# Retiming the ELU and final-layer epilogue steps across the Scalar, Vector and Tensor engines of a hand-synchronised graph kernel

A Trainium2 kernel in raw Bass, reviewed for correctness before it was run.

## The reference

~~~python
import numpy as np
import jax
import jax.numpy as jnp
def _softmax(x, axis=-1):
    return jax.nn.softmax(x, axis=axis)
def _gelu(x):
    return jax.nn.gelu(x, approximate=True)
def _silu(x):
    return jax.nn.silu(x)
def _sigmoid(x):
    return jax.nn.sigmoid(x)
def _layernorm(x, axis=-1, eps=1e-05):
    m = jnp.mean(x, axis=axis, keepdims=True)
    v = jnp.var(x, axis=axis, keepdims=True)
    return (x - m) / jnp.sqrt(v + eps)
def _scatter_add(tgt, idx, src, axis=0):
    return tgt.at[idx].add(src)
def _segment_sum(src, seg, n):
    return jax.ops.segment_sum(src, seg, n)
kernel_name = 'mk_adj_preln_d2_adj_r2_030b0f'
def setup_inputs(seed: int=0):
    np.random.seed(seed)
    _w = jnp.asarray
    def _rec_inputs():
        import jax
        import jax.numpy as jnp
        _gk = jax.random.key(seed)
        x = -0.0005207 + 1.001 * jax.random.normal(jax.random.fold_in(_gk, 1), (4096, 128), jnp.float32)
        _a = jax.random.bernoulli(jax.random.fold_in(_gk, 2), 0.000488281, (4096, 4096))
        _a = jnp.logical_or(_a, jnp.swapaxes(_a, -1, -2))
        _a = jnp.logical_or(_a, jnp.eye(4096, dtype=bool))
        _af = _a.astype(jnp.float32)
        _af = _af * jax.random.uniform(jax.random.fold_in(_gk, 3), (4096, 4096), jnp.float32, 0.05, 1)
        adj = _af
        return (x, adj)
    x, adj = _rec_inputs()
    def _L0_gnn_setup():
        import jax, jax.numpy as jnp
        import numpy as np
        IN_DIM = 128
        OUT_DIM = 128
        N = 8192
        key = jax.random.key(seed)
        k_x, k_adj, k_w, k_b = jax.random.split(key, 4)
        x = jax.random.normal(k_x, (N, IN_DIM), dtype=jnp.float32)
        adj = jax.random.uniform(k_adj, (N, N), dtype=jnp.float32)
        bound = 1.0 / np.sqrt(2 * IN_DIM)
        W = jax.random.uniform(k_w, (OUT_DIM, 2 * IN_DIM), dtype=jnp.float32, minval=-bound, maxval=bound)
        b = jax.random.uniform(k_b, (OUT_DIM,), dtype=jnp.float32, minval=-bound, maxval=bound)
        return {'x': x, 'adj': adj, 'W': W, 'b': b}
    _L0_gnn_all = _L0_gnn_setup()
    _L0_gnn_in = {k: v for k, v in _L0_gnn_all.items() if k in ('W', 'b')}
    del _L0_gnn_all
    def _L1_gnn_setup():
        import jax, jax.numpy as jnp
        import numpy as np
        N, D_IN, D_HID, D_OUT, K = (5000, 128, 128, 128, 3)
        def cheb_conv(x, L, W, b):
            Tx0 = x
            out = Tx0 @ W[0]
            Tx1 = L @ x
            out = out + Tx1 @ W[1]
            for k in range(2, W.shape[0]):
                Tx2 = 2.0 * (L @ Tx1) - Tx0
                out = out + Tx2 @ W[k]
                Tx0, Tx1 = (Tx1, Tx2)
            return out + b
        key = jax.random.key(seed)
        ks = jax.random.split(key, 4)
        x = jax.random.normal(ks[0], (N, D_IN), dtype=jnp.float32)
        L = jax.random.normal(ks[1], (N, N), dtype=jnp.float32) / jnp.sqrt(jnp.float32(N))
        W0 = jax.random.normal(ks[2], (K, D_IN, D_HID), dtype=jnp.float32) / jnp.sqrt(jnp.float32(D_IN))
        b0 = jnp.zeros((D_HID,), dtype=jnp.float32)
        W1 = jax.random.normal(ks[3], (K, D_HID, D_OUT), dtype=jnp.float32) / jnp.sqrt(jnp.float32(D_HID))
        b1 = jnp.zeros((D_OUT,), dtype=jnp.float32)
        return {'x': x, 'L': L, 'W0': W0, 'b0': b0, 'W1': W1, 'b1': b1}
    _L1_gnn_all = _L1_gnn_setup()
    _L1_gnn_in = {k: v for k, v in _L1_gnn_all.items() if k in ('W0', 'b0', 'W1', 'b1')}
    del _L1_gnn_all
    return {'x': x, 'adj': adj, 'L0_gnn_W': _L0_gnn_in['W'], 'L0_gnn_b': _L0_gnn_in['b'], 'L1_gnn_W0': _L1_gnn_in['W0'], 'L1_gnn_b0': _L1_gnn_in['b0'], 'L1_gnn_W1': _L1_gnn_in['W1'], 'L1_gnn_b1': _L1_gnn_in['b1']}
def reference(x, adj, L0_gnn_W, L0_gnn_b, L1_gnn_W0, L1_gnn_b0, L1_gnn_W1, L1_gnn_b1):
    import jax
    import jax.numpy as jnp
    def _L0_gnn_ref(x, adj, W, b):
        import jax, jax.numpy as jnp
        import numpy as np
        IN_DIM = 128
        OUT_DIM = 128
        N = 8192
        h_N = jnp.matmul(adj, x)
        h_cat = jnp.concatenate([x, h_N], axis=-1)
        out = jnp.maximum(jnp.einsum('nd,od->no', h_cat, W) + b, 0.0)
        return out
    def _L1_gnn_ref(x, L, W0, b0, W1, b1):
        import jax, jax.numpy as jnp
        import numpy as np
        N, D_IN, D_HID, D_OUT, K = (5000, 128, 128, 128, 3)
        def cheb_conv(x, L, W, b):
            Tx0 = x
            out = Tx0 @ W[0]
            Tx1 = L @ x
            out = out + Tx1 @ W[1]
            for k in range(2, W.shape[0]):
                Tx2 = 2.0 * (L @ Tx1) - Tx0
                out = out + Tx2 @ W[k]
                Tx0, Tx1 = (Tx1, Tx2)
            return out + b
        h = jax.nn.elu(cheb_conv(x, L, W0, b0))
        h = jax.nn.elu(cheb_conv(h, L, W1, b1))
        return h
    h = jnp.maximum(_layernorm(x, axis=-1), 0.0)
    x = x + _L0_gnn_ref(h, adj, L0_gnn_W, L0_gnn_b)
    h = jnp.maximum(_layernorm(x, axis=-1), 0.0)
    x = x + _L1_gnn_ref(h, adj, L1_gnn_W0, L1_gnn_b0, L1_gnn_W1, L1_gnn_b1)
    return x
_drawn_inputs = setup_inputs
def setup_inputs(seed=0):
    import zlib
    import numpy as np
    out = dict(_drawn_inputs(seed))
    spreads = {'L1_gnn_b0': (0.0, 0.649), 'L1_gnn_b1': (0.0, 0.8)}
    factors = {}
    for name, (base, spread) in spreads.items():
        noise = np.random.default_rng([zlib.crc32(name.encode()), seed]).standard_normal(out[name].shape)
        drawn = base * np.exp(spread * noise) if base else spread * noise
        out[name] = jnp.asarray(drawn.astype(out[name].dtype))
    for name, factor in factors.items():
        out[name] = (out[name] * factor).astype(out[name].dtype)
    return out
~~~

## The kernel before

This version passed the check below.

~~~python
from contextlib import ExitStack
import concourse.bass as bass
from concourse import mybir
F32 = mybir.dt.float32
F32R = mybir.dt.float32r
ALU = mybir.AluOpType
ACT = mybir.ActivationFunctionType
P = 128
N = 4096
BLOCKS = N // P
PANEL = 1024
PANELS = N // PANEL
TILES = BLOCKS
KEPT = 15
KEPT_TILES = 2
LOADED = TILES - KEPT_TILES
GROUP = 512
GROUPS = N // GROUP
PAIRS = LOADED // 2
RAW_SLOTS = 5
SPLIT_SLOTS = 4
EPS = 1e-5
DIRECT_UNTIL = 28
DIRECT = (4,13,22)
LAG = 2
STAGGER = {"LN": 10, "MID": 12, "ELU": 12, "LAST": 12}
AFTER = ["LN", "MID", "ELU", "MID", "LAST"]
W_SELF, W_NEIGH = 0, 1
W_ZERO = {0: 2, 1: 5}
W_ONE = {0: 3, 1: 6}
W_TWO = {0: 4, 1: 7}
WEIGHTS = 8
def forward(product, first):
    return first if product == 0 else product % 2 == 1
def tile_at(product, first, i):
    return i if forward(product, first) else TILES - 1 - i
def panel_at(product, step):
    return step if product % 2 == 0 else (3 * step + 3) & 3
def half_at(product, g):
    return g if product % 2 == 0 else 1 - g
def slot_at(product, n, slots):
    return n % slots if product % 2 == 0 else slots - 1 - n % slots
def direct(product, first, i):
    return product == 0 and (i < DIRECT_UNTIL and i % 4 < 2 if first else i in DIRECT)
def loaded_number(i):
    return i if i < KEPT else i - KEPT_TILES
def place_of(q):
    return q if q < KEPT else q + KEPT_TILES
def pair_place(product, panel, g, again=0):
    if product < 0:
        return 2 * panel + g
    if product == 0:
        return GROUPS + 4 * panel + 2 * again + g
    return 3 * GROUPS + GROUPS * (product - 1) + 2 * panel + g
def build(nc, x, adj_pairs, adj_kept, w0t, w1, w2, b0, b1, b2, out):
    with ExitStack() as ctx:
        def sb(name, shape, dt=F32):
            return ctx.enter_context(nc.sbuf_tensor(name, shape, dt))
        def sem(name):
            return ctx.enter_context(nc.semaphore(name))
        s_hi = [sb(f"s_hi{i}", [P, N], F32R) for i in range(2)]
        s_lo = [sb(f"s_lo{i}", [P, N], F32R) for i in range(2)]
        rest = sb("rest", [P, N])
        xres = sb("xres", [P, N])
        raw = sb("raw", [P, RAW_SLOTS, 2 * PANEL])
        kept = sb("kept", [P, PANELS * KEPT_TILES * PANEL])
        a_hi = sb("a_hi", [P, SPLIT_SLOTS, PANEL], F32R)
        a_lo = sb("a_lo", [P, SPLIT_SLOTS, PANEL], F32R)
        w_hi = sb("w_hi", [P, WEIGHTS, P], F32R)
        w_lo = sb("w_lo", [P, WEIGHTS, P], F32R)
        pair_hi = sb("pair_hi", [P, GROUP], F32R)
        pair_lo = sb("pair_lo", [P, GROUP], F32R)
        pre = sb("pre", [P, GROUP])
        expo = sb("expo", [P, GROUP])
        act_out = sb("act_out", [P, GROUP])
        opening = [act_out, pre]
        ident = sb("ident", [P, P])
        bias0 = sb("bias0", [P, P])
        bias_col = sb("bias_col", [P, 2])
        plain = sb("plain", [P, len(DIRECT) * P])
        eps = sb("eps", [P, 1])
        warm = sb("warm", [P, 1])
        stats = sb("stats", [P, BLOCKS, 6])
        meanvar = sb("meanvar", [P, BLOCKS, 2])
        std = sb("std", [P, BLOCKS])
        rstd = sb("rstd", [P, BLOCKS])
        shift = sb("shift", [P, BLOCKS])
        sums = ctx.enter_context(nc.psum_tensor("sums", [P, 2 * PANEL], F32))
        small_a = [ctx.enter_context(nc.psum_tensor(f"small_a{i}", [P, GROUP], F32)) for i in range(2)]
        small_b = [ctx.enter_context(nc.psum_tensor(f"small_b{i}", [P, GROUP], F32)) for i in range(2)]
        x_loaded = [sem(f"x_loaded{i}") for i in range(GROUPS)]
        w_loaded = sem("w_loaded")
        bias_loaded = sem("bias_loaded")
        raw_loaded = [sem(f"raw_loaded{i}") for i in range(RAW_SLOTS)]
        kept_loaded = sem("kept_loaded")
        zeros_ready = sem("zeros_ready")
        ident_ready = sem("ident_ready")
        eps_ready = sem("eps_ready")
        w_sub = sem("w_sub")
        w_made = sem("w_made")
        w_hi_ready = sem("w_hi_ready")
        w_lo_ready = sem("w_lo_ready")
        hi_ready = sem("hi_ready")
        lo_ready = sem("lo_ready")
        tile_used = sem("tile_used")
        pair_hi_ready = sem("pair_hi_ready")
        pair_lo_ready = sem("pair_lo_ready")
        pair_used = sem("pair_used")
        stat_hi_ready = sem("stat_hi_ready")
        stat_lo_ready = sem("stat_lo_ready")
        rest_ready = sem("rest_ready")
        plain_ready = sem("plain_ready")
        pre_ready = sem("pre_ready")
        res_ready = sem("res_ready")
        stats_ready = sem("stats_ready")
        meanvar_ready = sem("meanvar_ready")
        std_ready = sem("std_ready")
        rstd_ready = sem("rstd_ready")
        shift_ready = sem("shift_ready")
        neg_ready = sem("neg_ready")
        expo_ready = sem("expo_ready")
        norm_ready = sem("norm_ready")
        elu_ready = sem("elu_ready")
        turned = sem("turned")
        out_ready = sem("out_ready")
        stored = sem("stored")
        def used(product, step, i):
            return (product * PANELS + step) * TILES + i + 1
        def splits(product, step, i):
            if product == 0 and isinstance(step, int) and step == 0:
                return sum(not direct(0, True, n) for n in range(i + 1))
            if product:
                return (used(product, step, i) - SPLIT_SLOTS * product - DIRECT_UNTIL // 2
                        - (PANELS - 1) * len(DIRECT))
            return (TILES - len(DIRECT)) * step + (i + 1 - sum(n <= i for n in DIRECT)
                                                   - DIRECT_UNTIL // 2 + len(DIRECT))
        def splits_before(product):
            return splits(product - 1, PANELS - 1, TILES - 1)
        def loads(product, step, q):
            return (PAIRS // RAW_SLOTS * PANELS - 1) * product + PAIRS // RAW_SLOTS * step + q // RAW_SLOTS + 1
        def stat(product, k):
            return (product + 1) * GROUPS + k + 1
        rest_count = stat
        def norms(product, k):
            return (product + 1) * GROUPS + k + 1
        def elus(product, k):
            return 1 + (GROUPS if product == 4 else 0) + k + 1
        def residuals(k):
            return 1 + k + 1
        def turns(product, k):
            return {-1: 0, 0: 1, 2: 2, 4: 3}[product] * GROUPS + k + 1
        def cols(product, step, g):
            return bass.ds(panel_at(product, step) * PANEL + half_at(product, g) * GROUP, GROUP)
        def sum_cols(step, half):
            return bass.ds((step % 2) * PANEL + half * GROUP, GROUP)
        def blk(b):
            return slice(b * P, (b + 1) * P)
        def source(product, first, step, i):
            t = tile_at(product, first, i)
            if KEPT <= t < KEPT + KEPT_TILES:
                return kept[:, bass.ds((panel_at(product, step) * KEPT_TILES + t - KEPT) * PANEL, PANEL)]
            half = loaded_number(t) % 2
            return raw[:, slot_at(product, loaded_number(i) // 2, RAW_SLOTS), half * PANEL:(half + 1) * PANEL]
        def conv(product):
            return 0 if product < 3 else 1
        block = ctx.enter_context(nc.Block())
        @block.sync
        def _(sp):
            def load(product, first, step, q):
                if q >= RAW_SLOTS:
                    before = [place_of(2 * (q - RAW_SLOTS) + n) for n in range(2)]
                    if any(direct(product, first, i) for i in before):
                        sp.wait_ge(tile_used, used(product, step, before[1]))
                    elif product and first and before[1] < SPLIT_SLOTS:
                        sp.wait_ge(lo_ready, splits_before(product))
                    else:
                        sp.wait_ge(lo_ready, splits(product, step, before[1]))
                elif not first:
                    before = place_of(2 * (q + PAIRS - RAW_SLOTS) + 1)
                    if product == 0:
                        sp.wait_ge(tile_used, used(product, step - 1, before))
                    else:
                        sp.wait_ge(lo_ready, splits(product, step - 1, before))
                pair = q if forward(product, first) else PAIRS - 1 - q
                slot = slot_at(product, q, RAW_SLOTS)
                sp.dma_start(raw[:, slot, :], adj_pairs[bass.ds(panel_at(product, step) * PAIRS + pair, 1), :, :]
                             ).then_inc(raw_loaded[slot], 16)
            def load_kept(first, step):
                if not first:
                    sp.wait_ge(kept_loaded, 16 * step)
                sp.dma_start(kept[:, bass.ds(step * KEPT_TILES * PANEL, KEPT_TILES * PANEL)],
                             adj_kept[bass.ds(step, 1), :, :]).then_inc(kept_loaded, 16)
            def load_x(k):
                sp.dma_start(xres[:, k * GROUP:(k + 1) * GROUP],
                             x[:, k * GROUP:(k + 1) * GROUP]).then_inc(x_loaded[k], 16)
            def store(step):
                for g in range(2):
                    sp.wait_ge(out_ready, 2 * step + g + 1)
                    where = bass.ds(step * PANEL + g * GROUP, GROUP)
                    sp.dma_start(out[:, where], xres[:, where]).then_inc(stored, 16)
            def panel_loads(product, first, step):
                for q in range(RAW_SLOTS if product and first else 0, PAIRS):
                    load(product, first, step, q)
                    if product == 0 and first and q % 2 == 0 and q // 2 + 2 < GROUPS:
                        load_x(q // 2 + 2)
                    if product == 0 and q == KEPT // 2 - RAW_SLOTS:
                        load_kept(first, step)
                    if product == 4 and not first and q == PAIRS - 2:
                        store(step - 1)
            load_x(0)
            load_x(1)
            for product in range(5):
                panel_loads(product, True, 0)
                with sp.Fori(1, PANELS) as step:
                    panel_loads(product, False, step)
            store(PANELS - 1)
            sp.wait_ge(stored, 16 * GROUPS)
        @block.gpsimd
        def _(pool):
            nc.gpsimd.memset(eps[:], EPS).then_inc(eps_ready, 1)
            nc.gpsimd.memset(expo[:], 0.0).then_inc(elu_ready, 1)
            nc.gpsimd.memset(pre[:], 0.0).then_inc(res_ready, 1)
            nc.gpsimd.memset(ident[:], 0.0).then_inc(zeros_ready, 1)
            pool.wait_ge(zeros_ready, 1)
            nc.gpsimd.affine_select(out=ident[:], in_=ident[:], compare_op=ALU.not_equal, fill=1.0,
                                    base=0, pattern=[[-1, P]], channel_multiplier=1
                                    ).then_inc(ident_ready, 1)
        @block.scalar
        def _(act):
            def split_hi(product, first, step, i):
                if (product and first and i < SPLIT_SLOTS) or direct(product, first, i):
                    return
                t = tile_at(product, first, i)
                if KEPT <= t < KEPT + KEPT_TILES:
                    if product == 0:
                        act.wait_ge(kept_loaded, 16 * (step + 1))
                else:
                    q = loaded_number(i) // 2
                    if not (product and first and q < RAW_SLOTS):
                        act.wait_ge(raw_loaded[slot_at(product, q, RAW_SLOTS)], 16 * loads(product, step, q))
                if not (product == 0 and first and i < SPLIT_SLOTS):
                    act.wait_ge(tile_used, used(product, step, i - SPLIT_SLOTS))
                nc.scalar.activation(a_hi[:, slot_at(product, i, SPLIT_SLOTS), :], source(product, first, step, i),
                                     ACT.Copy).then_inc(hi_ready, 1)
            def sums_to_pair(product, step, g):
                act.wait_ge(tile_used, used(product, step, TILES - 1))
                act.wait_ge(pair_used, pair_place(product, step, g))
                nc.scalar.activation(pair_hi[:], sums[:, sum_cols(step, half_at(product, g))],
                                     ACT.Copy).then_inc(pair_hi_ready, 1)
            def norm_std(n, first):
                act.wait_ge(meanvar_ready, n)
                nc.scalar.activation(std[:, first:first + 4], meanvar[:, first:first + 4, 1], ACT.Sqrt,
                                     bias=eps[:]).then_inc(std_ready, 1)
            def norm_opening(k):
                act.wait_ge(shift_ready, k + 1)
                if k == 1:
                    act.wait_ge(res_ready, 1)
                if k >= 2:
                    act.wait_ge(turned, k - 1)
                    act.wait_ge(stat_lo_ready, k - 1)
                    act.wait_ge(tile_used, used(0, 0, 4 * (k - 2) + 1))
                for b in range(4):
                    last = nc.scalar.activation(opening[k % 2][:, blk(b)], xres[:, (4 * k + b) * P:(4 * k + b + 1) * P],
                                                ACT.Relu, bias=shift[:, 4 * k + b:4 * k + b + 1],
                                                scale=rstd[:, 4 * k + b:4 * k + b + 1])
                last.then_inc(norm_ready, 1)
                act.wait_ge(norm_ready, k + 1)
                nc.scalar.activation(s_hi[0][:, k * GROUP:(k + 1) * GROUP], opening[k % 2][:],
                                     ACT.Copy).then_inc(stat_hi_ready, 1)
                for n, i in enumerate(DIRECT):
                    t = tile_at(0, False, i)
                    if t // 4 == k:
                        nc.scalar.activation(plain[:, blk(n)], opening[k % 2][:, blk(t % 4)],
                                             ACT.Copy).then_inc(plain_ready, 1)
            def norm_apply(product, step, g, first):
                k = 2 * step + g
                act.wait_ge(shift_ready, norms(product, k))
                act.wait_ge(turned, norms(product, k - 1))
                act.wait_ge(stat_lo_ready, stat(product, k - 1))
                for b in range(4):
                    last = nc.scalar.activation(act_out[:, blk(b)],
                                                xres[:, bass.ds(step * PANEL + (4 * g + b) * P, P)], ACT.Relu,
                                                bias=shift[:, first + b:first + b + 1],
                                                scale=rstd[:, first + b:first + b + 1])
                last.then_inc(norm_ready, 1)
                act.wait_ge(norm_ready, norms(product, k))
                nc.scalar.activation(s_hi[(product + 1) % 2][:, cols(0, step, g)], act_out[:],
                                     ACT.Copy).then_inc(stat_hi_ready, 1)
            def turned_to_pair(product, step, g):
                act.wait_ge(turned, turns(product, 2 * step + g))
                act.wait_ge(pair_used, pair_place(product, step, g, 1))
                nc.scalar.activation(pair_hi[:], small_a[g][:], ACT.Copy).then_inc(pair_hi_ready, 1)
            def stat_high(product, step, g):
                nc.scalar.activation(s_hi[(product + 1) % 2][:, cols(product, step, g)], small_a[g][:],
                                     ACT.Copy).then_inc(stat_hi_ready, 1)
            def rest_from_product(product, step, g):
                act.wait_ge(pair_used, pair_place(product, step, g, 1) + 1)
                if product == 0:
                    act.wait_ge(bias_loaded, 48)
                c = 0 if product == 0 else 1
                nc.scalar.activation(rest[:, cols(product, step, g)], small_b[g][:], ACT.Identity,
                                     bias=bias_col[:, c:c + 1]).then_inc(rest_ready, 1)
            def after(product, step, i):
                kind = AFTER[product]
                for g in range(2):
                    k = 2 * step + g
                    s = i - LAG - STAGGER[AFTER[product]] * g
                    if kind in ("LN", "MID") and s == 0:
                        sums_to_pair(product, step, g)
                    if kind == "LN" and s == 9:
                        norm_std(norms(0, k), 4 * g)
                    if kind == "LN" and s == 12:
                        norm_apply(product, step, g, 4 * g)
                    if kind == "LN" and s == 15:
                        turned_to_pair(product, step, g)
                    if kind == "LN" and s == 19:
                        rest_from_product(product, step, g)
                    if kind == "MID" and s == 4:
                        act.wait_ge(pair_used, pair_place(product, step, g) + 1)
                        stat_high(product, step, g)
                    if kind in ("ELU", "LAST") and s == 1:
                        n = elus(product, k)
                        act.wait_ge(pre_ready, GROUPS + n - 1)
                        act.wait_ge(elu_ready, n - 1)
                        nc.scalar.activation(expo[:], pre[:], ACT.Relu, scale=-1.0).then_inc(neg_ready, 1)
                        act.wait_ge(neg_ready, n - 1)
                        nc.scalar.activation(expo[:], expo[:], ACT.Exp, scale=-1.0).then_inc(expo_ready, 1)
                    if kind == "ELU" and s == 6:
                        act.wait_ge(turned, turns(product, k))
                        stat_high(product, step, g)
                    if kind == "ELU" and s == 7:
                        act.wait_ge(pair_used, pair_place(product, step, g))
                        nc.scalar.activation(pair_hi[:], act_out[:], ACT.Copy).then_inc(pair_hi_ready, 1)
                    if kind == "ELU" and s == 12:
                        rest_from_product(product, step, g)
            act.dma_start(rest[:, 0:2 * P], w0t).then_inc(w_loaded, 16)
            act.dma_start(rest[:, 2 * P:5 * P], w1).then_inc(w_loaded, 16)
            act.dma_start(rest[:, 5 * P:8 * P], w2).then_inc(w_loaded, 16)
            act.dma_start(bias0[:], b0).then_inc(bias_loaded, 16)
            act.dma_start(bias_col[:, 0:1], b1).then_inc(bias_loaded, 16)
            act.dma_start(bias_col[:, 1:2], b2).then_inc(bias_loaded, 16)
            act.wait_ge(eps_ready, 1)
            nc.scalar.activation(warm[:], eps[:], ACT.Sqrt)
            norm_std(1, 0)
            norm_opening(0)
            norm_std(2, 4)
            for i in range(TILES):
                k, r = i // 4, i % 4
                split_hi(0, True, 0, i)
                if i == 0:
                    act.wait_ge(w_made, 1)
                    nc.scalar.activation(w_hi[:, :, :], rest[:, 0:WEIGHTS * P].rearrange("p (w n) -> p w n", n=P),
                                         ACT.Copy).then_inc(w_hi_ready, 1)
                if r == 1:
                    turned_to_pair(-1, k // 2, k % 2)
                if r == 2 and k + 1 < GROUPS:
                    norm_opening(k + 1)
                if r == 2 and k + 2 < GROUPS:
                    norm_std(k + 3, 4 * k + 8)
            for product in range(5):
                if product:
                    for i in range(TILES):
                        split_hi(product, True, 0, i)
                        after(product - 1, PANELS - 1, i)
                with act.Fori(1, PANELS) as step:
                    for i in range(TILES):
                        split_hi(product, False, step, i)
                        after(product, step - 1, i)
            for i in range(TILES):
                after(4, PANELS - 1, i)
        @block.vector
        def _(dve):
            def split_lo(product, first, step, i):
                if (product and first and i < SPLIT_SLOTS) or direct(product, first, i):
                    return
                dve.wait_ge(hi_ready, splits(product, step, i))
                slot = slot_at(product, i, SPLIT_SLOTS)
                nc.vector.tensor_tensor(a_lo[:, slot, :], source(product, first, step, i),
                                        a_hi[:, slot, :].bitcast(F32), ALU.subtract).then_inc(lo_ready, 1)
            def pair_low(product, step, g, src, again=0):
                dve.wait_ge(pair_hi_ready, pair_place(product, step, g, again) + 1)
                nc.vector.tensor_tensor(pair_lo[:], src, pair_hi[:].bitcast(F32),
                                        ALU.subtract).then_inc(pair_lo_ready, 1)
            def stat_low(product, step, g, src):
                dve.wait_ge(stat_hi_ready, stat(product, 2 * step + g))
                buf, where = (product + 1) % 2, cols(max(product, 0), step, g)
                nc.vector.tensor_tensor(s_lo[buf][:, where], src, s_hi[buf][:, where].bitcast(F32),
                                        ALU.subtract).then_inc(stat_lo_ready, 1)
            def norm_stats(step, g, first):
                for b in range(4):
                    last = nc.vector.bn_stats(stats[:, first + b, :],
                                              xres[:, bass.ds(step * PANEL + (4 * g + b) * P, P)])
                last.then_inc(stats_ready, 1)
            def norm_meanvar(first):
                for b in range(4):
                    last = nc.vector.bn_aggr(meanvar[:, first + b, :], stats[:, first + b, :])
                last.then_inc(meanvar_ready, 1)
            def norm_scale(n, first):
                where = slice(first, first + 4)
                dve.wait_ge(std_ready, n)
                nc.vector.reciprocal(rstd[:, where], std[:, where]).then_inc(rstd_ready, 1)
                dve.wait_ge(rstd_ready, n)
                nc.vector.scalar_tensor_tensor(out=shift[:, where], in0=meanvar[:, where, 0], scalar=-1.0,
                                               in1=rstd[:, where], op0=ALU.mult, op1=ALU.mult
                                               ).then_inc(shift_ready, 1)
            def rest_opening(k):
                dve.wait_ge(pair_used, k + 1)
                if k == 0:
                    dve.wait_ge(bias_loaded, 48)
                for b in range(4):
                    last = nc.vector.tensor_tensor(rest[:, k * GROUP + b * P:k * GROUP + (b + 1) * P],
                                                   small_b[k % 2][:, blk(b)], bias0[:], ALU.add)
                last.then_inc(rest_ready, 1)
            def ahead(product, step, i):
                for g in range(2):
                    k = 2 * step + g
                    s = i - LAG - STAGGER[AFTER[product]] * g
                    if AFTER[product] == "LN" and s == 6:
                        dve.wait_ge(res_ready, residuals(k))
                    if AFTER[product] == "LN" and s == 8:
                        dve.wait_ge(stats_ready, norms(0, k))
            def after(product, step, i):
                kind = AFTER[product]
                for g in range(2):
                    k = 2 * step + g
                    s = i - LAG - STAGGER[AFTER[product]] * g
                    here = cols(product, step, g)
                    panel_sums = sums[:, sum_cols(step, half_at(product, g))]
                    if kind in ("LN", "MID") and s == 0:
                        pair_low(product, step, g, panel_sums)
                    if kind == "LN" and s == 4:
                        dve.wait_ge(pair_used, pair_place(product, step, g) + 1)
                        dve.wait_ge(rest_ready, GROUPS)
                        dve.wait_ge(res_ready, residuals(k) - 1)
                        nc.vector.tensor_tensor(pre[:], small_a[g][:], rest[:, here], ALU.add).then_inc(pre_ready, 1)
                    if kind == "LN" and s == 5:
                        dve.wait_ge(pre_ready, k + 1)
                        nc.vector.scalar_tensor_tensor(out=xres[:, here], in0=pre[:], scalar=0.0,
                                                       in1=xres[:, here], op0=ALU.max,
                                                       op1=ALU.add).then_inc(res_ready, 1)
                    if kind == "LN" and s == 6:
                        norm_stats(step, g, 4 * g)
                    if kind == "LN" and s == 8:
                        norm_meanvar(4 * g)
                    if kind == "LN" and s == 10:
                        norm_scale(norms(0, k), 4 * g)
                    if kind == "LN" and s == 13:
                        stat_low(product, step, g, act_out[:])
                    if kind == "LN" and s == 16:
                        pair_low(product, step, g, small_a[g][:], 1)
                    if kind == "MID" and s == 4:
                        stat_low(product, step, g, small_a[g][:])
                    if kind == "MID" and s == 8:
                        dve.wait_ge(pair_used, pair_place(product, step, g) + 1)
                        dve.wait_ge(rest_ready, rest_count(product - 1, GROUPS - 1))
                        nc.vector.tensor_tensor(rest[:, here], small_b[g][:], rest[:, here],
                                                ALU.add).then_inc(rest_ready, 1)
                    if kind in ("ELU", "LAST"):
                        n = elus(product, k)
                        if s == 0:
                            dve.wait_ge(tile_used, used(product, step, TILES - 1))
                            dve.wait_ge(rest_ready, rest_count(product - 1, GROUPS - 1))
                            dve.wait_ge(elu_ready, n - 1)
                            nc.vector.tensor_tensor(pre[:], panel_sums, rest[:, here], ALU.add).then_inc(pre_ready, 1)
                        if s == 3:
                            dve.wait_ge(expo_ready, n - 1)
                            dve.wait_ge(turned, turns(product, k) - 1)
                            dve.wait_ge(pair_lo_ready, pair_place(2, step, g) if product == 2
                                        else pair_place(3, PANELS - 1, 1) + 1)
                            nc.vector.scalar_tensor_tensor(out=act_out[:], in0=expo[:], scalar=1.0, in1=pre[:],
                                                           op0=ALU.subtract, op1=ALU.max).then_inc(elu_ready, 1)
                    if kind == "ELU" and s == 6:
                        stat_low(product, step, g, small_a[g][:])
                    if kind == "ELU" and s == 9:
                        pair_low(product, step, g, act_out[:])
                    if kind == "LAST" and s == 7:
                        dve.wait_ge(turned, turns(product, k))
                        nc.vector.tensor_tensor(xres[:, here], small_a[g][:], xres[:, here],
                                                ALU.add).then_inc(out_ready, 1)
            for k in range(2):
                dve.wait_ge(x_loaded[k], 16)
                norm_stats(0, k, 4 * k)
                dve.wait_ge(stats_ready, k + 1)
                norm_meanvar(4 * k)
                norm_scale(k + 1, 4 * k)
            stat_low(-1, 0, 0, opening[0][:])
            for i in range(TILES):
                k, r = i // 4, i % 4
                split_lo(0, True, 0, i)
                if i == 0:
                    dve.wait_ge(w_loaded, 48)
                    raw_w = rest[:, 0:WEIGHTS * P].rearrange("p (w n) -> p w n", n=P)
                    for c in range(2):
                        last = nc.vector.tensor_tensor(raw_w[:, W_ZERO[c], :], raw_w[:, W_ZERO[c], :],
                                                       raw_w[:, W_TWO[c], :], ALU.subtract)
                    last.then_inc(w_sub, 1)
                    dve.wait_ge(w_sub, 1)
                    for c in range(2):
                        last = nc.vector.tensor_scalar(raw_w[:, W_TWO[c], :], raw_w[:, W_TWO[c], :], 2.0, None,
                                                       ALU.mult)
                    last.then_inc(w_made, 1)
                    dve.wait_ge(w_hi_ready, 1)
                    nc.vector.tensor_tensor(w_lo[:, :, :], raw_w, w_hi[:, :, :].bitcast(F32),
                                            ALU.subtract).then_inc(w_lo_ready, 1)
                if r == 0 and k + 2 < GROUPS:
                    dve.wait_ge(x_loaded[k + 2], 16)
                    norm_stats((k + 2) // 2, k % 2, 4 * k + 8)
                if r == 1:
                    pair_low(-1, k // 2, k % 2, small_a[k % 2][:])
                    if k + 2 < GROUPS:
                        dve.wait_ge(stats_ready, k + 3)
                        norm_meanvar(4 * k + 8)
                if r == 2 and k + 1 < GROUPS:
                    stat_low(-1, (k + 1) // 2, (k + 1) % 2, opening[(k + 1) % 2][:])
                if r == 3:
                    if k == 1:
                        dve.wait_ge(w_lo_ready, 1)
                    if k:
                        rest_opening(k - 1)
                    if k + 2 < GROUPS:
                        norm_scale(k + 3, 4 * k + 8)
            rest_opening(GROUPS - 1)
            for product in range(5):
                if product:
                    for i in range(TILES):
                        ahead(product - 1, PANELS - 1, i)
                        split_lo(product, True, 0, i)
                        after(product - 1, PANELS - 1, i)
                with dve.Fori(1, PANELS) as step:
                    for i in range(TILES):
                        ahead(product, step - 1, i)
                        split_lo(product, False, step, i)
                        after(product, step - 1, i)
            for i in range(TILES):
                after(4, PANELS - 1, i)
        @block.tensor
        def _(pe):
            def multiply(product, first, step, i):
                buf, t, slot = product % 2, tile_at(product, first, i), slot_at(product, i, SPLIT_SLOTS)
                fresh = not (product and first and i < SPLIT_SLOTS)
                if first:
                    pe.wait_ge(stat_lo_ready, stat(product - 1, i // 4))
                def part(weights, moving, start=False, stop=False):
                    for half in range(2):
                        last = nc.tensor.matmul(sums[:, sum_cols(step, half)], weights[:, blk(t)],
                                                moving[:, slot, half * GROUP:(half + 1) * GROUP],
                                                start=start, stop=stop)
                    return last
                if fresh:
                    pe.wait_ge(hi_ready, splits(product, step, i))
                part(s_lo[buf], a_hi, start=(i == 0))
                part(s_hi[buf], a_hi)
                if fresh:
                    pe.wait_ge(lo_ready, splits(product, step, i))
                part(s_hi[buf], a_lo, stop=(i == TILES - 1)).then_inc(tile_used, 1)
            def pair_rows(dst, w):
                for b in range(4):
                    nc.tensor.matmul(dst[:, blk(b)], pair_hi[:, blk(b)], w_hi[:, w, :], start=True, stop=False)
                    nc.tensor.matmul(dst[:, blk(b)], pair_hi[:, blk(b)], w_lo[:, w, :], start=False, stop=False)
                    last = nc.tensor.matmul(dst[:, blk(b)], pair_lo[:, blk(b)], w_hi[:, w, :], start=False, stop=True)
                return last
            def pair_columns(dst, w):
                nc.tensor.matmul(dst[:], w_lo[:, w, :], pair_hi[:], start=True, stop=False)
                nc.tensor.matmul(dst[:], w_hi[:, w, :], pair_hi[:], start=False, stop=False)
                return nc.tensor.matmul(dst[:], w_hi[:, w, :], pair_lo[:], start=False, stop=True)
            def multiply_direct(first, step, i):
                t = tile_at(0, first, i)
                if KEPT <= t < KEPT + KEPT_TILES:
                    pe.wait_ge(kept_loaded, 16 * (step + 1))
                else:
                    q = loaded_number(i) // 2
                    pe.wait_ge(raw_loaded[q % RAW_SLOTS], 16 * loads(0, step, q))
                if first:
                    pe.wait_ge(norm_ready, i // 4 + 1)
                    weights = opening[i // 4 % 2][:, blk(i % 4)]
                else:
                    pe.wait_ge(plain_ready, len(DIRECT))
                    weights = plain[:, blk(DIRECT.index(i))]
                tile = source(0, first, step, i)
                for half in range(2):
                    last = nc.tensor.matmul(sums[:, sum_cols(step, half)], weights,
                                            tile[:, half * GROUP:(half + 1) * GROUP], start=(i == 0), stop=False)
                last.then_inc(tile_used, 1)
            def turn(dst, src=act_out):
                for b in range(4):
                    last = nc.tensor.transpose(dst[:, blk(b)], src[:, blk(b)], ident[:])
                last.then_inc(turned, 1)
            def after(product, step, i):
                kind = AFTER[product]
                for g in range(2):
                    k = 2 * step + g
                    s = i - LAG - STAGGER[AFTER[product]] * g
                    if kind == "LN" and s == 0:
                        pe.wait_ge(pair_lo_ready, pair_place(product, step, g) + 1)
                        pair_rows(small_a[g], W_NEIGH).then_inc(pair_used, 1)
                    if kind == "LN" and s == 12:
                        pe.wait_ge(norm_ready, norms(product, k))
                        pe.wait_ge(pre_ready, k + 1)
                        turn(small_a[g])
                    if kind == "LN" and s == 16:
                        pe.wait_ge(pair_lo_ready, pair_place(product, step, g, 1) + 1)
                        pe.wait_ge(rest_ready, rest_count(product, k) - 2)
                        pair_columns(small_b[g], W_ZERO[0]).then_inc(pair_used, 1)
                    if kind == "MID" and s == 0:
                        pe.wait_ge(pair_lo_ready, pair_place(product, step, g) + 1)
                        pe.wait_ge(stat_lo_ready, stat(product, k) - 2)
                        pe.wait_ge(rest_ready, rest_count(product, k) - 2)
                        pair_rows(small_a[g], W_TWO[conv(product)])
                        pair_columns(small_b[g], W_ONE[conv(product)]).then_inc(pair_used, 1)
                    if kind in ("ELU", "LAST") and s == 4:
                        pe.wait_ge(elu_ready, elus(product, k))
                        if product == 2:
                            pe.wait_ge(stat_lo_ready, stat(product, k) - 2)
                        turn(small_a[g])
                    if kind == "ELU" and s == 10:
                        pe.wait_ge(pair_lo_ready, pair_place(product, step, g) + 1)
                        pe.wait_ge(rest_ready, rest_count(product, k) - 2)
                        pair_columns(small_b[g], W_ZERO[1]).then_inc(pair_used, 1)
            pe.wait_ge(ident_ready, 1)
            pe.wait_ge(norm_ready, 1)
            turn(small_a[0], opening[0])
            for i in range(TILES):
                k, r = i // 4, i % 4
                if direct(0, True, i):
                    multiply_direct(True, 0, i)
                else:
                    multiply(0, True, 0, i)
                if r == 2:
                    if k == 0:
                        pe.wait_ge(w_lo_ready, 1)
                    pe.wait_ge(pair_lo_ready, k + 1)
                    if k >= 2:
                        pe.wait_ge(rest_ready, k - 1)
                    pair_rows(small_b[k % 2], W_SELF).then_inc(pair_used, 1)
                if r == 3 and k + 1 < GROUPS:
                    pe.wait_ge(norm_ready, k + 2)
                    if k >= 1:
                        pe.wait_ge(pair_lo_ready, k)
                    turn(small_a[(k + 1) % 2], opening[(k + 1) % 2])
            for product in range(5):
                if product:
                    for i in range(TILES):
                        multiply(product, True, 0, i)
                        after(product - 1, PANELS - 1, i)
                with pe.Fori(1, PANELS) as step:
                    for i in range(TILES):
                        if direct(product, False, i):
                            multiply_direct(False, step, i)
                        else:
                            multiply(product, False, step, i)
                        after(product, step - 1, i)
            for i in range(TILES):
                after(4, PANELS - 1, i)
def kernel(**inputs):
    import numpy as np
    import concourse.bacc as bacc
    from concourse import mybir as mb
    from concourse.bass_utils import run_bass_kernel_spmd
    a = {k: np.asarray(v) for k, v in inputs.items()}
    def rows(m):
        return np.ascontiguousarray(m.reshape(-1, P, P).transpose(1, 0, 2).reshape(P, -1))
    tiles = a["adj"].reshape(PANELS, PANEL, TILES, P).transpose(0, 2, 3, 1)
    def pairs(some):
        return np.ascontiguousarray(some.reshape(-1, 2, P, PANEL).transpose(0, 2, 1, 3)).reshape(-1, P, 2 * PANEL)
    arrays = {
        "x": rows(a["x"]),
        "adj_pairs": pairs(np.concatenate([tiles[:, :KEPT], tiles[:, KEPT + KEPT_TILES:]], axis=1)),
        "adj_kept": pairs(tiles[:, KEPT:KEPT + KEPT_TILES]),
        "w0t": rows(a["L0_gnn_W"].T),
        "w1": rows(a["L1_gnn_W0"].reshape(-1, P)),
        "w2": rows(a["L1_gnn_W1"].reshape(-1, P)),
        "b0": np.ascontiguousarray(np.broadcast_to(a["L0_gnn_b"], (P, P))),
        "b1": a["L1_gnn_b0"].reshape(P, 1),
        "b2": a["L1_gnn_b1"].reshape(P, 1),
    }
    nc = bacc.Bacc("TRN2", target_bir_lowering=False, num_devices=1,
                   dynamic_dma_scratch_size=1024)
    args = [nc.dram_tensor(f"in_{k}", v.shape, mb.dt.from_np(v.dtype), kind="ExternalInput").ap()
            for k, v in arrays.items()]
    out = nc.dram_tensor("out", (P, N), F32, kind="ExternalOutput").ap()
    build(nc, *args, out)
    r = run_bass_kernel_spmd(nc, [{f"in_{k}": v for k, v in arrays.items()}], core_ids=[0])
    got = r.results[0]["out"]
    return np.ascontiguousarray(got.reshape(P, BLOCKS, P).transpose(1, 0, 2)).reshape(N, P)
~~~

## The change

The change moves the epilogue of the two ELU products to different tile positions within the panel loop. The Vector engine forms the ELU result one tile earlier, and the Tensor engine transposes it two tiles earlier. The Scalar engine picks up the transposed block and the pair operand one tile later, and the Tensor engine issues the pair product two tiles earlier. The dataflow and the semaphore waits stay as they were, so the aim is a tighter overlap of the epilogue with the split-and-multiply stream.

~~~diff
--- before.py
+++ after.py
@@ -324,12 +324,12 @@
                         act.wait_ge(elu_ready, n - 1)
                         nc.scalar.activation(expo[:], pre[:], ACT.Relu, scale=-1.0).then_inc(neg_ready, 1)
                         act.wait_ge(neg_ready, n - 1)
                         nc.scalar.activation(expo[:], expo[:], ACT.Exp, scale=-1.0).then_inc(expo_ready, 1)
-                    if kind == "ELU" and s == 6:
+                    if kind == "ELU" and s == 7:
                         act.wait_ge(turned, turns(product, k))
                         stat_high(product, step, g)
-                    if kind == "ELU" and s == 7:
+                    if kind == "ELU" and s == 8:
                         act.wait_ge(pair_used, pair_place(product, step, g))
                         nc.scalar.activation(pair_hi[:], act_out[:], ACT.Copy).then_inc(pair_hi_ready, 1)
                     if kind == "ELU" and s == 12:
                         rest_from_product(product, step, g)
@@ -461,9 +461,9 @@
                             dve.wait_ge(tile_used, used(product, step, TILES - 1))
                             dve.wait_ge(rest_ready, rest_count(product - 1, GROUPS - 1))
                             dve.wait_ge(elu_ready, n - 1)
                             nc.vector.tensor_tensor(pre[:], panel_sums, rest[:, here], ALU.add).then_inc(pre_ready, 1)
-                        if s == 3:
+                        if s == 2:
                             dve.wait_ge(expo_ready, n - 1)
                             dve.wait_ge(turned, turns(product, k) - 1)
                             dve.wait_ge(pair_lo_ready, pair_place(2, step, g) if product == 2
                                         else pair_place(3, PANELS - 1, 1) + 1)
@@ -606,14 +606,14 @@
                         pe.wait_ge(stat_lo_ready, stat(product, k) - 2)
                         pe.wait_ge(rest_ready, rest_count(product, k) - 2)
                         pair_rows(small_a[g], W_TWO[conv(product)])
                         pair_columns(small_b[g], W_ONE[conv(product)]).then_inc(pair_used, 1)
-                    if kind in ("ELU", "LAST") and s == 4:
+                    if kind in ("ELU", "LAST") and s == 2:
                         pe.wait_ge(elu_ready, elus(product, k))
                         if product == 2:
                             pe.wait_ge(stat_lo_ready, stat(product, k) - 2)
                         turn(small_a[g])
-                    if kind == "ELU" and s == 10:
+                    if kind == "ELU" and s == 8:
                         pe.wait_ge(pair_lo_ready, pair_place(product, step, g) + 1)
                         pe.wait_ge(rest_ready, rest_count(product, k) - 2)
                         pair_columns(small_b[g], W_ZERO[1]).then_inc(pair_used, 1)
             pe.wait_ge(ident_ready, 1)
~~~

## The check

The check is the build for the chip, then a run in the instruction-level simulator with its race detector on. The run must end, and the outputs must be finite and agree with the reference within bounds. The ways it can end:

A. it passes
B. a data race: two accesses to the same memory (SBUF, PSUM or DRAM) that nothing orders, a PSUM bank conflict among them
C. a semaphore race: a wait that different increments can meet, or an increment or clear that is not ordered with a wait and can change what the wait sees
D. deadlock or hang: instructions wait on each other for ever, whether the build finds the cycle, the simulator stops, or the run times out
E. NaN or inf turns up in an output or on the way
F. wrong values: finite, but they differ from the reference by more than the check allows
G. a read of memory that was never written or still holds another tile's data, or an access out of bounds
H. the build refuses the kernel: no space, an operand or instruction that the hardware rules do not allow, or a check of the builder such as low-precision accumulation
I. the chip stops the program with an error

## The review, before the run

Only the program positions of existing blocks move. No wait value, address or increment changes. The risks are therefore a cycle between the in-order engine streams, and an ordering that only the old positions supplied.

**New order for one ELU half** (i = s + 2 + 12g):
- DVE 0: `pre`.
- ACT 1: `expo`.
- DVE 2: `act_out`.
- PE 2: `turn`.
- DVE 6: `stat_low`.
- ACT 7: `stat_high`.
- ACT 8: `pair_hi`.
- PE 8: `pair_columns`.
- DVE 9: `pair_low`.
- ACT 12: `rest_from_product`.

**Deadlock.** Two waits now look forward in position, and they deserve the least trust.

- DVE at s=6 waits for `stat_hi_ready`, which ACT raises at s=7.
  - ACT must first pass `split_hi` of tile s=7, which needs `used(product, step, i - SPLIT_SLOTS)`, the tile at s=3.
  - PE can finish that tile, because DVE runs `split_lo` before `after` and has already split through s=6.
  - ACT then needs `turned` from PE at s=2. That needs `elu_ready` from DVE at s=2, which is already past.
- PE at s=8 waits for `pair_lo_ready`, which DVE raises at s=9.
  - PE has already used tile s=8, so ACT may split up to s=12.
  - DVE reaches s=9 once `hi_ready` for that tile and `pair_hi_ready` from ACT at s=8 have arrived. Neither needs PE beyond s=5.
- PE at s=2 waits for DVE at s=2, which waits for ACT at s=1, which waits for DVE at s=0. None of these runs ahead of the four-slot window.

Raw loads do not close a cycle. Five slots hold ten tiles, and a reload waits for splits about nine tiles back. In product 4 the `store(step - 1)` placed before the last pair needs DVE at i=21. That precedes the tiles of q=14, and LAST's s=7 did not move.

**Product boundary.** While product 3 runs its first panel, `multiply` waits for `stat(product - 1, i // 4)`. DVE produces k=6 at i=8 and k=7 at i=20. PE needs them at i=24 and i=28. The first four tiles skip the splits, so ACT reaches s=1 (i=3) freely.

**`act_out`.** DVE overwrites it after `turned >= turns - 1` and the `pair_lo_ready` wait. For product 2, k=0 these are 16 and 32, which match the earlier turns and pairs. The previous half's `pair_low` is at i=11 or i=23, before the next write in DVE order. ACT's read at s=8 follows `turned`, which follows `elu_ready`.

**`small_a`.** ELU's `turn` keeps `stat_lo_ready >= stat(product, k) - 2`, so both earlier readers have finished. For k=0 this is stat(1,6), the last user of that bank. In LAST, DVE's read at s=7 of the previous panel precedes the `elu_ready` increment that PE waits for. Product 3's readers are covered by product 4's first-panel `stat_lo_ready` waits.

**`small_b`, `pair_hi`, `pair_lo`.** `rest_ready >= rest_count(product, k) - 2` still guards the bank. ACT still waits for `pair_used` before it rewrites `pair_hi`, and DVE follows through `pair_hi_ready`.

**`pre`, `expo`, `rest`.** The `elu_ready`, `expo_ready` and `rest_ready` waits are explicit and do not depend on position. ACT's write of `rest` follows the pair chain, which follows DVE's read.

**Semaphores.** Each moved increment stays on its engine and in the same order within its stream. The mixed producers of `rest_ready` remain separated by the pair chain, and every trip counts as before.

**PSUM.** The banks are four for `sums` and two each for `small_a` and `small_b`, eight in all. The moved PE work sits between whole tiles. Its `start` touches only its own bank, so the open `sums` groups survive.

**Tail.** The final `after(4, PANELS-1, i)` loop has no multiplies, and its waits run DVE, ACT, DVE, PE, DVE. The largest position is i=26, inside 32.

Shapes, dtypes and arithmetic are unchanged, so the values should match the earlier version.

Chances: A 93%, B 2%, C 1%, D 3%, E 0%, F 1%, G 0%, H 0%, I 0%.

Forecast: A

## The result

The version passed the check.

## An earlier try

An earlier version of this change deadlocked:

~~~text
DeadlockException: Deadlock detected!
simulate(): machine quiescent with 14 timeline(s) still parked — deadlock:
  core 0 I-1456: parked on SemWait { wait: SyncWait { sync_type: semaphore, id: 128, ant_name: Some("pair_used"), wait_mode: sem_ge_reg, wait_value: None, wait_reg: Some("Activation_tmp_1453") }, receive_overhead_ns: 4 }
  core 0 I-266: parked on SemWait { wait: SyncWait { sync_type: semaphore, id: 124, ant_name: Some("lo_ready"), wait_mode: sem_ge_imm, wait_value: Some(105), wait_reg: None }, receive_overhead_ns: 0 }
  core 0 I-3412: parked on SemWait { wait: SyncWait { sync_type: semaphore, id: 123, ant_name: Some("hi_ready"), wait_mode: sem_ge_reg, wait_value: None, wait_reg: Some("DVE_tmp_3409") }, receive_overhead_ns: 7 }
  core 0 I-3414: parked on DeviceAcquire { device: Engine { engine: DVE, component: WAIT_STAGE }, role: OTHER, parts: DeviceParts { mask: 65535, mode: 0 } }
  core 0 I-3416: parked on DeviceAcquire { device: Engine { engine: DVE, component: WAIT_STAGE }, role: OTHER, parts: DeviceParts { mask: 65535, mode: 0 } }
[cut]
~~~

From that version to this one:

~~~diff
--- before.py
+++ after.py
@@ -22,7 +22,7 @@
 EPS = 1e-5
 DIRECT_UNTIL = 28
 DIRECT = (4,13,22)
-LAG = 3
+LAG = 2
 STAGGER = {"LN": 10, "MID": 12, "ELU": 12, "LAST": 12}
 AFTER = ["LN", "MID", "ELU", "MID", "LAST"]
 W_SELF, W_NEIGH = 0, 1
@@ -325,10 +325,10 @@
                         nc.scalar.activation(expo[:], pre[:], ACT.Relu, scale=-1.0).then_inc(neg_ready, 1)
                         act.wait_ge(neg_ready, n - 1)
                         nc.scalar.activation(expo[:], expo[:], ACT.Exp, scale=-1.0).then_inc(expo_ready, 1)
-                    if kind == "ELU" and s == 6:
+                    if kind == "ELU" and s == 7:
                         act.wait_ge(turned, turns(product, k))
                         stat_high(product, step, g)
-                    if kind == "ELU" and s == 7:
+                    if kind == "ELU" and s == 8:
                         act.wait_ge(pair_used, pair_place(product, step, g))
                         nc.scalar.activation(pair_hi[:], act_out[:], ACT.Copy).then_inc(pair_hi_ready, 1)
                     if kind == "ELU" and s == 12:
@@ -462,7 +462,7 @@
                             dve.wait_ge(rest_ready, rest_count(product - 1, GROUPS - 1))
                             dve.wait_ge(elu_ready, n - 1)
                             nc.vector.tensor_tensor(pre[:], panel_sums, rest[:, here], ALU.add).then_inc(pre_ready, 1)
-                        if s == 3:
+                        if s == 2:
                             dve.wait_ge(expo_ready, n - 1)
                             dve.wait_ge(turned, turns(product, k) - 1)
                             dve.wait_ge(pair_lo_ready, pair_place(2, step, g) if product == 2
@@ -607,12 +607,12 @@
                         pe.wait_ge(rest_ready, rest_count(product, k) - 2)
                         pair_rows(small_a[g], W_TWO[conv(product)])
                         pair_columns(small_b[g], W_ONE[conv(product)]).then_inc(pair_used, 1)
-                    if kind in ("ELU", "LAST") and s == 4:
+                    if kind in ("ELU", "LAST") and s == 2:
                         pe.wait_ge(elu_ready, elus(product, k))
                         if product == 2:
                             pe.wait_ge(stat_lo_ready, stat(product, k) - 2)
                         turn(small_a[g])
-                    if kind == "ELU" and s == 10:
+                    if kind == "ELU" and s == 8:
                         pe.wait_ge(pair_lo_ready, pair_place(product, step, g) + 1)
                         pe.wait_ge(rest_ready, rest_count(product, k) - 2)
                         pair_columns(small_b[g], W_ZERO[1]).then_inc(pair_used, 1)
~~~

## Which parts matter

Each of these was run through the same check:

- the change without its part at lines 328 to 331 (from `if kind == "ELU" and s == 6:`) of the kernel before: passed the check
- the change without its part at lines 465 to 465 (from `if s == 3:`) of the kernel before: passed the check
- the change without its part at lines 610 to 610 (from `if kind in ("ELU", "LAST") and s == 4:`) of the kernel before: passed the check

## Why

The edit moves existing blocks to other tile positions; no wait value, increment or operand differs. It holds if no in-order stream now waits for something that a later position of its own must release, and if every reuse of a buffer is still ordered by a wait. The position is `i = s + LAG + STAGGER * g`, with `LAG = 2` and a stagger of 12 for ELU and LAST.

**DVE waits ahead of ACT.** `stat_low` at s=6 waits for `stat_hi_ready`, which ACT raises at s=7. Before that, ACT must pass `split_hi` of the same tile, which waits on `used(product, step, i - SPLIT_SLOTS)`, the tile at s=3. DVE split that tile three positions before s=6. PE's only ELU stop of this half before it is the `turn` at s=2, which waits for DVE's s=2, already behind DVE.

**PE waits ahead of DVE.** `pair_columns` at s=8 waits for `pair_lo_ready`, raised by DVE at s=9. DVE first needs tile s=9 split, and ACT splits it once the tile at s=5 is used. PE issued that three positions earlier. With `pair_columns` at s=5 the chain would still complete. At s=4 PE would hold back the very tile that ACT needs, and the streams would lock (neither was run).

**Buffers.**
- `act_out` is rewritten after `turned, turns(product, k) - 1` and the `pair_lo_ready` wait. That covers the transpose, the ACT copy and the DVE subtraction.
- `small_a` in product 2 keeps `stat_lo_ready, stat(product, k) - 2`. For k=0 that is 23, or `stat(1, 6)`, the last user of the bank.
- `small_b` keeps `rest_ready, rest_count(product, k) - 2`.

None of these depends on a position.

**End of the trip.** The latest ELU step is 12 + 2 + 12 = 26, and the latest LAST step is 7 + 2 + 12 = 21. LN is the tightest: s=19 for g=1 falls at 19 + 2 + 10 = 31, the last tile of 32.

The earlier try shows what one more would do. It was the kernel before with `LAG = 3`, so that LN step falls at 32 and is never emitted. `rest_from_product` for g=1 is then missing in every panel. The opening leaves `rest_ready` at 8, k=0 makes it 9 and k=2 makes it 10. PE's waits for k=1 to 3 are 8, 9 and 10, and all are met. For k=4, in trip `step` = 3 of product 0, the wait is 11.

- PE stops at s=16 (i=19) and does not raise `pair_used`.
- ACT, later in code order at s=19 (i=22), waits for that `pair_used`.
- DVE passes tile 22, which is in `DIRECT`, and waits for `hi_ready` of tile 23.
- SP has finished product 0's loads and waits in product 1 for `lo_ready` 105, which is `splits_before(1)` = 18 + 3 × 29.

The printed waits on `pair_used`, `hi_ready` and `lo_ready` 105 fit this. PE's own line is not among those printed. The stall lies in product 0, before any ELU code runs, so the ELU moves did not cure it; the return to `LAG = 2` did. The new positions with `LAG = 3` were not run, but the LN code is the same.

**Parts left out.** Three parts were each restored to the old position alone, and each run passed. With DVE back at s=3, PE's `turn` at s=2 waits one position ahead and still completes. So each of these three parts can be left out alone.

The evidence does not show the `pair_columns` move left out, two parts left out together, or any timing, so whether the overlap improved is open.

## On a chip

The pass shows order and values in the simulator. Nothing shown says that it covers the error of ScalarE's real tables: the Trainium skill's "ScalarE: Activation LUTs" page measures `exp` off by up to 165 ULP, and `Exp` and `Sqrt` both feed this output. Nothing shown measures time on a chip.

## The review in hindsight

The forecast was right. What decided it was finding the two waits that now look forward (DVE s=6 on ACT s=7, PE s=8 on DVE s=9) and setting each against the four split slots: "Neither needs PE beyond s=5." The buffer waits were also checked with correct numbers, such as 16 and 32 for product 2, k=0.

There are two small flaws. The Tail paragraph speaks of the `after(4, PANELS-1, i)` loop and says "The largest position is i=26, inside 32", but 26 is ELU's last step; LAST ends at 7 + 2 + 12 = 21. And the review never counted LN, whose last step sits at 31 with no tile to spare. The change does not touch it, so the forecast is unharmed, but it is the edge that the earlier try fell over.

## What to carry to other kernels

When steps are hung on tile numbers with `if s == n`, compute the largest position for every kind and half; one past the loop's end drops the step silently, and its missing increment may stall the kernel only panels later. When a block moves across in-order engines, list the waits that now look to a later position on another engine, and check that the other engine can get there with the tiles already consumed. Here both forward waits stayed inside the four-slot window, every buffer reuse stayed ordered by a semaphore wait, and the run passed.
